# A change to a kernel

A Trainium2 kernel in Tile for eight cores. Each change is traced through the code before it is run; then its result is given, and at the end why.

## The reference

~~~python
import numpy as np
import jax
import jax.numpy as jnp
def _softmax(x, axis=-1):
    return jax.nn.softmax(x, axis=axis)
def _gelu(x):
    return jax.nn.gelu(x, approximate=True)
def _silu(x):
    return jax.nn.silu(x)
def _sigmoid(x):
    return jax.nn.sigmoid(x)
def _layernorm(x, axis=-1, eps=1e-05):
    m = jnp.mean(x, axis=axis, keepdims=True)
    v = jnp.var(x, axis=axis, keepdims=True)
    return (x - m) / jnp.sqrt(v + eps)
def _scatter_add(tgt, idx, src, axis=0):
    return tgt.at[idx].add(src)
def _segment_sum(src, seg, n):
    return jax.ops.segment_sum(src, seg, n)
kernel_name = 'mk_seq_preln_d1_jaxref_r8_d7b363'
def setup_float32(seed: int=0):
    np.random.seed(seed)
    _w = jnp.asarray
    def _L0_attn_setup():
        import jax, jax.numpy as jnp
        import numpy as np
        NUM_HEADS = 16
        DIM = 128
        key = jax.random.key(0)
        kx, kwq, kbq, kwk, kbk = jax.random.split(key, 5)
        B, N, C = (2, 256, DIM)
        s = 1.0 / np.sqrt(C)
        return {'x': jax.random.normal(kx, (B, N, C), dtype=jnp.float32), 'Wq': jax.random.normal(kwq, (C, C), dtype=jnp.float32) * s, 'bq': jax.random.normal(kbq, (C,), dtype=jnp.float32) * 0.01, 'Wk': jax.random.normal(kwk, (C, C), dtype=jnp.float32) * s, 'bk': jax.random.normal(kbk, (C,), dtype=jnp.float32) * 0.01}
    _L0_attn_in = _L0_attn_setup()
    def _L0_ffn_setup():
        import jax, jax.numpy as jnp
        import numpy as np
        D_MODEL = 128
        N_EXPERTS = 8
        TOP_K = 2
        FFN_HIDDEN = 4 * D_MODEL
        key = jax.random.key(0)
        ks = jax.random.split(key, 6)
        def xavier(k, shape):
            fan_in, fan_out = (shape[-2], shape[-1])
            lim = jnp.sqrt(6.0 / (fan_in + fan_out))
            return jax.random.uniform(k, shape, jnp.float32, -lim, lim)
        x = jax.random.normal(ks[0], (4, 256, D_MODEL), jnp.float32)
        w_gate = xavier(ks[1], (N_EXPERTS, D_MODEL))
        W1 = xavier(ks[2], (N_EXPERTS, D_MODEL, FFN_HIDDEN))
        b1 = jnp.zeros((N_EXPERTS, FFN_HIDDEN), jnp.float32)
        W2 = xavier(ks[3], (N_EXPERTS, FFN_HIDDEN, D_MODEL))
        b2 = jnp.zeros((N_EXPERTS, D_MODEL), jnp.float32)
        return {'x': x, 'w_gate': w_gate, 'W1': W1, 'b1': b1, 'W2': W2, 'b2': b2}
    _L0_ffn_in = _L0_ffn_setup()
    _d = {'L0_attn_x': _L0_attn_in['x'], 'L0_attn_Wq': _L0_attn_in['Wq'], 'L0_attn_bq': _L0_attn_in['bq'], 'L0_attn_Wk': _L0_attn_in['Wk'], 'L0_attn_bk': _L0_attn_in['bk'], 'L0_ffn_w_gate': _L0_ffn_in['w_gate'], 'L0_ffn_W1': _L0_ffn_in['W1'], 'L0_ffn_b1': _L0_ffn_in['b1'], 'L0_ffn_W2': _L0_ffn_in['W2'], 'L0_ffn_b2': _L0_ffn_in['b2']}
    _x0 = _d['L0_attn_x']
    _d['L0_attn_x'] = jax.random.normal(jax.random.fold_in(jax.random.key(0), 1), (4, 512, 128), dtype=_x0.dtype)
    del _x0
    return _d
def reference_float32(L0_attn_x, L0_attn_Wq, L0_attn_bq, L0_attn_Wk, L0_attn_bk, L0_ffn_w_gate, L0_ffn_W1, L0_ffn_b1, L0_ffn_W2, L0_ffn_b2):
    def _L0_attn_ref(x, Wq, bq, Wk, bk):
        import jax, jax.numpy as jnp
        import numpy as np
        NUM_HEADS = 16
        DIM = 128
        B, N, C = x.shape
        H = NUM_HEADS
        Dh = C // H
        q = (x @ Wq + bq).reshape(B, N, H, Dh).transpose(0, 2, 1, 3)
        k = (x @ Wk + bk).reshape(B, N, H, Dh).transpose(0, 2, 1, 3)
        v = k
        scale = C ** (-0.5)
        attn = jnp.einsum('bhnd,bhmd->bhnm', q, k) * scale
        attn = jax.nn.softmax(attn, axis=-1)
        out = jnp.einsum('bhnm,bhmd->bhnd', attn, v)
        return out.transpose(0, 2, 1, 3).reshape(B, N, C)
    def _L0_ffn_ref(x, w_gate, W1, b1, W2, b2):
        import jax, jax.numpy as jnp
        import numpy as np
        D_MODEL = 128
        N_EXPERTS = 8
        TOP_K = 2
        FFN_HIDDEN = 4 * D_MODEL
        B, S, D = x.shape
        flat_x = x.reshape(-1, D)
        gate = jax.nn.softmax(flat_x @ w_gate.T, axis=-1)
        topk_scores, topk_idx = jax.lax.top_k(gate, TOP_K)
        cw = (jax.nn.one_hot(topk_idx, N_EXPERTS, dtype=flat_x.dtype) * topk_scores[..., None]).sum(axis=1)
        h = jax.nn.gelu(jnp.einsum('td,edh->teh', flat_x, W1) + b1, approximate=False)
        y = jnp.einsum('teh,ehd->ted', h, W2) + b2
        out = jnp.einsum('ted,te->td', y, cw)
        return out.reshape(B, S, D)
    x = L0_attn_x
    x = x + _L0_attn_ref(_layernorm(x, axis=-1), L0_attn_Wq, L0_attn_bq, L0_attn_Wk, L0_attn_bk)
    x = x + _L0_ffn_ref(_layernorm(x, axis=-1), L0_ffn_w_gate, L0_ffn_W1, L0_ffn_b1, L0_ffn_W2, L0_ffn_b2)
    return x
_drawn_inputs = setup_float32
def setup_float32(seed=0):
    import zlib
    import numpy as np
    out = dict(_drawn_inputs(seed))
    spreads = {'L0_ffn_b1': (0.0, 0.1), 'L0_ffn_b2': (0.0, 0.1)}
    factors = {'L0_attn_bq': 37.686, 'L0_attn_bk': 3.684}
    for name, (base, spread) in spreads.items():
        noise = np.random.default_rng([zlib.crc32(name.encode()), seed]).standard_normal(out[name].shape)
        drawn = base * np.exp(spread * noise) if base else spread * noise
        out[name] = jnp.asarray(drawn.astype(out[name].dtype))
    for name, factor in factors.items():
        out[name] = (out[name] * factor).astype(out[name].dtype)
    return out
def setup_inputs():
    return {k: jnp.asarray(v).astype(jnp.bfloat16) for k, v in setup_float32(0).items()}
def reference(**inputs):
    out = reference_float32(**{k: v.astype(jnp.float32) for k, v in inputs.items()})
    return jax.tree.map(lambda v: v.astype(jnp.bfloat16), out)
~~~

## The kernel

This version passes the check below.

~~~python
import numpy as np
import ml_dtypes
from concourse import mybir, bass
AF = mybir.ActivationFunctionType
ALU = mybir.AluOpType
AX = mybir.AxisListType
ET = mybir.EngineType
BF = mybir.dt.bfloat16
F32 = mybir.dt.float32
SCALE = 128.0 ** -0.5
SAFE = 60.0
EPS = 1e-5
def input_shard_spec():
    return {"L0_attn_x": (("core_a", "core_b"), None, None)}
def kernel(tc, ins, outs):
    nc = tc.nc
    out = outs[0]
    with (
        tc.sbuf_pool(name="cst", bufs=1) as cst,
        tc.sbuf_pool(name="wk", bufs=2) as wk,
        tc.sbuf_pool(name="wkp", bufs=4) as wkp,
        tc.sbuf_pool(name="wkg", bufs=8) as wkg,
        tc.psum_pool(name="ps_s", bufs=2) as ps_s,
        tc.psum_pool(name="ps_a", bufs=2) as ps_a,
        tc.psum_pool(name="ps_m", bufs=2) as ps_m,
    ):
        everyA = cst.tile([128, 8, 128], BF, name="everyA")
        everyB = cst.tile([128, 8, 128], BF, name="everyB")
        mineA = cst.tile([128, 128], BF, name="mineA")
        mineB = cst.tile([128, 128], BF, name="mineB")
        with tc.manual_schedule(engines={ET.PE, ET.Activation, ET.DVE, ET.Pool, ET.SP}):
            dsrc = cst.tile([128, 128], BF, name="dsrc")
            nc.vector.memset(dsrc[:], 1.0)
            ones = dsrc
            epst = cst.tile([128, 1], F32, name="epst")
            nc.vector.memset(epst[:], EPS)
            mhalf = cst.tile([128, 1], F32, name="mhalf")
            nc.vector.memset(mhalf[:], -0.5)
            brow = cst.tile([128, 2, 128], BF, name="brow")
            nc.vector.memset(brow[:], 0.0)
            esc = cst.tile([128, 1], F32, name="esc")
            nc.vector.memset(esc[:], SCALE)
            bqm = cst.tile([128, 544], BF, name="bqm")
            nc.vector.memset(bqm[:], 0.0)
            wqm = cst.tile([128, 544], BF, name="wqm")
            nc.vector.memset(wqm[:], 0.0)
            sel = cst.tile([128, 128], BF, name="sel")
            nc.vector.memset(sel[:], 0.0)
            nc.vector.memset(sel[0:1, :], 1.0)
            half = nc.vector.snap(nc.vector.partition_id() % 2)
            x_sb = cst.tile([128, 2, 2, 128], BF, name="x_sb")
            nc.sync.dma_start(out=x_sb[:], in_=ins["L0_attn_x"][0].rearrange("(h p t) d -> p h t d", h=2, t=2))
            wkq = cst.tile([128, 2, 128], BF, name="wkq")
            c_dr = nc.inline_tensor(np.eye(128, dtype=np.float32).astype(ml_dtypes.bfloat16), name="c_ident")
            ident = cst.tile([128, 128], BF, name="ident")
            nc.sync.dma_start(out=ident[:], in_=c_dr[:, :])
            bkr = brow[:, 0, :]
            nc.sync.dma_start(out=brow[0:1, 1, :], in_=ins["L0_attn_bq"][:].unsqueeze(0))
            nc.sync.dma_start(out=brow[0:1, 0, :], in_=ins["L0_attn_bk"][:].unsqueeze(0))
            nc.sync.dma_start(out=wkq[:, 1, :], in_=ins["L0_attn_Wq"][:, :])
            nc.scalar.preload_act_table_set("natural_log_exp_and_others")
            nc.sync.dma_start(out=wkq[:, 0, :], in_=ins["L0_attn_Wk"][:, :])
            wg = cst.tile([8, 128], BF, name="wg")
            nc.sync.dma_start(out=wg[:], in_=ins["L0_ffn_w_gate"][:, :])
            b2t = cst.tile([8, 128], BF, name="b2t")
            nc.sync.dma_start(out=b2t[:], in_=ins["L0_ffn_b2"][:, :])
            w1 = cst.tile([128, 8, 512], BF, name="w1")
            w1b = cst.tile([128, 8, 512], BF, name="w1b")
            nc.sync.dma_start(out=w1[0:1, :, :], in_=ins["L0_ffn_b1"][:, :].unsqueeze(0))
            for e in (0, 4):
                nc.sync.dma_start(out=w1[1:128, e:e + 4, :], in_=ins["L0_ffn_W1"][e:e + 4, 1:128, :].rearrange("e d h -> d e h"))
                nc.sync.dma_start(out=w1b[1:128, e:e + 4, :], in_=ins["L0_ffn_W1"][e:e + 4, 0, :].unsqueeze(0).to_broadcast([127, 4, 512]))
            w1p = cst.tile([128, 8, 512], BF, name="w1p")
            w2 = cst.tile([128, 8, 4, 128], BF, name="w2")
            nc.sync.dma_start(out=w2[:], in_=ins["L0_ffn_W2"].rearrange("e (c p) d -> p e c d", c=4))
            kT = cst.tile([128, 4, 128], BF, name="kT")
            vaug = cst.tile([128, 4, 16, 10], BF, name="vaug")
            qm = cst.tile([128, 2, 4, 128], BF, name="qm")
            xown = cst.tile([128, 2, 128], F32, name="xown")
            def diag(a):
                return a.rearrange("p (j s) -> p j s", s=136)[:, :, 0:128].rearrange("p j (g c) -> p j g c", c=32)[:, :, :, 0:8]
            nc.gpsimd.memset(vaug[:, :, :, 8:10], 1.0)
            nc.gpsimd.tensor_copy(diag(bqm[0:1, :]), brow[0:1, 1, :].rearrange("p (g j d) -> p j g d", g=4, j=4))
            nc.gpsimd.tensor_copy(diag(wqm[:]), wkq[:, 1, :].rearrange("p (g j d) -> p j g d", g=4, j=4))
            nc.gpsimd.memset(w1b[0:1, :, :], 0.0)
            def xs_v(i):
                return x_sb[:, bass.ds(half if i < 2 else 1 - half, 1), i % 2, :].squeeze(1)
            def dummy(o, n, start=False):
                while n > 0:
                    m = min(n, 512)
                    w = o.shape[-1]
                    m = min(m, w)
                    if m > 128:
                        m -= m % 128
                        nc.tensor.matmul(o[:, 0:m], lhsT=dsrc[:], rhs=dsrc[:].unsqueeze(1).to_broadcast([128, m // 128, 128]),
                                         start=start, stop=True, skip_group_check=True)
                    else:
                        nc.tensor.matmul(o[:, 0:m], lhsT=dsrc[:], rhs=dsrc[:, 0:m], start=start, stop=True, skip_group_check=True)
                    n -= m
            def dummy_ct(o, n):
                for cg in range(4):
                    nc.tensor.matmul(o[32 * cg:32 * cg + 32, 0:n], lhsT=dsrc[:, 0:32],
                                     rhs=dsrc[:, 0:64].unsqueeze(1).to_broadcast([128, n // 64, 64]), start=True, stop=True, skip_group_check=True)
            st = cst.tile([128, 4, 6], F32, name="st")
            mv = cst.tile([128, 4, 2], F32, name="mv")
            lg = cst.tile([128, 4], F32, name="lg")
            rs = cst.tile([128, 4], F32, name="rs")
            xn = cst.tile([128, 4, 128], BF, name="xn")
            xnT = cst.tile([128, 4, 128], BF, name="xnT")
            wup = ps_s.tile([128, 1024], F32, name="s")
            dummy(wup[:, 0:512], 3200, True)
            nc.vector.bn_stats(st[:, 0, :], xs_v(0))
            nc.vector.bn_stats(st[:, 1, :], xs_v(1))
            nc.vector.bn_aggr(mv[:, 0, :], st[:, 0, :])
            nc.scalar.activation(lg[:, 0:1], mv[:, 0, 1:2], AF.Ln, bias=epst[:])
            nc.scalar.activation(rs[:, 0:1], lg[:, 0:1], AF.Exp, scale=-0.5)
            nc.vector.bn_stats(st[:, 2, :], xs_v(2))
            nc.vector.bn_stats(st[:, 3, :], xs_v(3))
            for i in range(1, 4):
                nc.vector.bn_aggr(mv[:, i, :], st[:, i, :])
            nc.scalar.activation(lg[:, 1:4], mv[:, 1:4, 1], AF.Ln, bias=epst[:])
            nc.scalar.activation(rs[:, 1:4], lg[:, 1:4], AF.Exp, scale=-0.5)
            def norm(i):
                nc.vector.tensor_scalar(xn[:, i, :], xs_v(i), mv[:, i, 0:1], rs[:, i:i + 1], op0=ALU.subtract, op1=ALU.mult)
            norm(0)
            def q_proj(pq, j, js, t):
                nc.tensor.matmul(pq[:, j, :], lhsT=wqm[:, 128 * js:128 * js + 128], rhs=xnT[:, t, :],
                                 start=False, stop=True, skip_group_check=True)
            def q_bias(pq, j, js):
                nc.tensor.matmul(pq[:, j, :], lhsT=bqm[:, 128 * js:128 * js + 128], rhs=ones[:],
                                 start=(j == 0), stop=False, skip_group_check=True)
            pq = [ps_a.tile([128, 2, 128], F32, name="acc") for _ in range(2)]
            for b in range(2):
                for j in range(2):
                    q_bias(pq[b], j, 2 * b + j)
            pk = ps_m.tile([128, 2, 128], F32, name="m")
            nc.tensor.matmul(pk[:, 0, :], lhsT=bkr, rhs=ones[:], start=True, stop=False, skip_group_check=True)
            dummy(wup[:, 0:512], 128, True)
            pt0 = ps_m.tile([128, 128], BF, name="m")
            nc.tensor.transpose(pt0[:], xn[:, 0, :], ident[:])
            nc.vector.tensor_copy(xnT[:, 0, :], pt0[:])
            dummy(wup[:, 0:512], 384, True)
            nc.tensor.matmul(pk[:, 0, :], lhsT=wkq[:, 0, :], rhs=xnT[:, 0, :], start=False, stop=True, skip_group_check=True)
            for b in range(2):
                for j in range(2):
                    q_proj(pq[b], j, 2 * b + j, 0)
            norm(1)
            nc.scalar.activation(kT[:, 0, :], pk[:, 0, :], AF.Copy)
            nc.vector.tensor_copy(qm[:, 0, 0:2, :], pq[0][:])
            nc.scalar.activation(qm[:, 0, 2:4, :], pq[1][:], AF.Copy)
            def tile_T(i, n):
                pt = ps_m.tile([128, n, 128], BF, name="m")
                for k in range(n):
                    nc.tensor.transpose(pt[:, k, :], xn[:, i + k, :], ident[:])
                nc.vector.tensor_copy(xnT[:, i:i + n, :], pt[:])
            def tile_K(i, n):
                p = ps_m.tile([128, n, 128], F32, name="m")
                pf = p[:].rearrange("p a b -> p (a b)")
                nc.tensor.matmul(p[:], lhsT=bkr, rhs=ones[:].unsqueeze(1).to_broadcast([128, n, 128]), start=True, stop=False, skip_group_check=True)
                nc.tensor.matmul(pf, lhsT=wkq[:, 0, :], rhs=xnT[:, i:i + n, :].rearrange("p a b -> p (a b)"), start=False, stop=True, skip_group_check=True)
                nc.vector.tensor_copy(kT[:, i:i + n, :], p[:])
            def tile_V(i):
                p = ps_m.tile([128, 128], F32, name="m")
                nc.tensor.matmul(p[:], lhsT=ones[:], rhs=bkr, start=True, stop=False, skip_group_check=True)
                nc.tensor.matmul(p[:], lhsT=xnT[:, i, :], rhs=wkq[:, 0, :], start=False, stop=True, skip_group_check=True)
                nc.vector.tensor_copy(vaug[:, i, :, 0:8], p[:].rearrange("p (h d) -> p h d", d=8))
            def q_B(half_):
                p = ps_m.tile([128, 2, 128], F32, name="m")
                for j in range(2):
                    q_bias(p, j, 2 * half_ + j)
                for j in range(2):
                    q_proj(p, j, 2 * half_ + j, 1)
                nc.vector.tensor_copy(qm[:, 1, 2 * half_:2 * half_ + 2, :], p[:])
            tri = cst.tile([128, 8, 8], F32, name="tri")
            en = cst.tile([128, 8], F32, name="en")
            wg0 = cst.tile([128, 8], F32, name="wg0")
            wgT = cst.tile([128, 8], BF, name="wgT")
            def late_const():
                pt = ps_m.tile([128, 8], BF, name="m")
                nc.tensor.transpose(pt[:], wg[:], ident[0:8, 0:8])
                nc.vector.tensor_copy(wgT[:], pt[:])
            def late_pool():
                nc.gpsimd.memset(tri[:], 0.0)
                for e in range(1, 8):
                    nc.gpsimd.memset(tri[:, e, 0:e], 1.0)
                nc.gpsimd.memset(en[:], float(np.exp(1.0)))
            def late_const2():
                pt = ps_m.tile([128, 8], F32, name="m")
                nc.tensor.matmul(pt[:], lhsT=sel[:], rhs=wgT[:], start=True, stop=True, skip_group_check=True)
                nc.vector.tensor_copy(wg0[:], pt[:])
                nc.vector.memset(wgT[0:1, :], 0.0)
                for t in range(2):
                    nc.vector.memset(xn2c[t][:, 0:1], 1.0)
            xn2c = [cst.tile([128, 128], BF, name="xn2c%d" % t) for t in range(2)]
            POOL_E = (0, 1, 4, 5, 6, 7)
            def prep(e):
                eng = nc.gpsimd if e in POOL_E else nc.vector
                eng.tensor_tensor(out=w1p[:, e, :], in0=w1[:, e, :], in1=w1b[:, e, :], op=ALU.subtract)
            def own_x():
                nc.vector.tensor_copy(xown[:, 0, :], xs_v(0))
                nc.vector.tensor_copy(xown[:, 1, :], xs_v(1))
            batches = [(t, kc, gp) for t in range(2) for kc in range(4) for gp in range(2)]
            DUMMY = {0: 256, 1: 256, 2: 256, 5: 448, 6: 448, 7: 192, 8: 192, 9: 448, 10: 448, 11: 384}
            stiles, ptiles, av, avd = {}, {}, {}, {}
            FB = 8
            def emit_S(i):
                t, kc, gp = batches[i]
                stiles[i] = ps_s.tile([128, 2, 4, 128], F32, name="s")
                mm_S(i)
            def mm_S(i):
                t, kc, gp = batches[i]
                s = stiles[i]
                for g2 in range(2):
                    g = 2 * gp + g2
                    nc.tensor.matmul(s[:, g2, :, :], lhsT=kT[32 * g:32 * g + 32, kc, :], rhs=qm[32 * g:32 * g + 32, t, :, :],
                                     start=True, stop=True, skip_group_check=True)
            def emit_exp(i):
                s = stiles[i]
                p = wkp.tile([128, 8, 128], BF, name="p")
                nc.scalar.activation(p[:], s[:].rearrange("p a b c -> p (a b) c"), AF.Exp, scale=(esc[:] if i > FB else SCALE))
                ptiles[i] = p
            xy = [None, None]
            def av_init(f):
                xy[f] = ps_a.tile([128, 2, 2, 128], F32, name="acc")
                nc.vector.memset(xy[f][:], 0.0)
            def emit_AV(i):
                t, kc, gp = batches[i]
                p = ptiles[i]
                for hh in range(8):
                    cg, j = hh % 4, hh // 4
                    nc.tensor.matmul(xy[gp][32 * cg:32 * cg + 9, t, j, :], lhsT=vaug[:, kc, 8 * gp + 4 * j + cg, 0:9], rhs=p[:, hh, :],
                                     start=False, stop=(kc == 3), skip_group_check=True)
            R = {}
            avs, avt = {}, {}
            def av_copy(t, f):
                if f == 0:
                    avs[t] = wk.tile([128, 4, 128], BF, name="avs")
                nc.vector.tensor_copy(avs[t][:, 2 * f:2 * f + 2, :], xy[f][:, t])
            def av_T(t, f):
                if f == 0:
                    avt[t] = ps_m.tile([128, 4, 128], BF, name="m")
                for j in range(2):
                    nc.tensor.transpose(avt[t][:, 2 * f + j, :], avs[t][:, 2 * f + j, :], ident[:])
            def av_TB():
                avt[1] = ps_m.tile([128, 4, 128], F32, name="m")
                for j in range(4):
                    nc.tensor.matmul(avt[1][:, j, :], lhsT=avs[1][:, j, :], rhs=ident[:], start=(j == 0), stop=False, skip_group_check=True)
            def emit_AVd(i):
                t, kc, gp = batches[i]
                p = ptiles[i]
                for hh in range(8):
                    cg, j = hh % 4, hh // 4
                    nc.tensor.matmul(avt[1][:, 2 * gp + j, 32 * cg:32 * cg + 9], lhsT=p[:, hh, :], rhs=vaug[:, kc, 8 * gp + hh, 0:9],
                                     start=False, stop=True, skip_group_check=True)
            def resid(t):
                x2t = wk.tile([128, 128], F32, name="x2")
                R[t] = {"x2": x2t}
                src = avt[t][:].rearrange("p j (g c) -> p j g c", c=32)
                rc = wk.tile([128, 4, 4], F32, name="rc")
                nc.vector.reciprocal(rc[:], src[:, :, :, 8])
                nc.vector.tensor_tensor(out=x2t[:].rearrange("p (j g c) -> p j g c", j=4, g=4), in0=src[:, :, :, 0:8],
                                        in1=rc[:].unsqueeze(3).to_broadcast([128, 4, 4, 8]), op=ALU.mult)
                nc.vector.tensor_tensor(out=x2t[:], in0=x2t[:], in1=xown[:, t, :], op=ALU.add)
            def ln2_a(t):
                r = R[t]
                st2 = wk.tile([128, 6], F32, name="st2")
                mv2 = wk.tile([128, 2], F32, name="mv2")
                nc.vector.bn_stats(st2[:], r["x2"][:])
                nc.vector.bn_aggr(mv2[:], st2[:])
                rs2 = wk.tile([128, 1], F32, name="rs2")
                ve2 = wk.tile([128, 1], F32, name="ve2")
                nc.vector.tensor_scalar(ve2[:], mv2[:, 1:2], EPS, None, op0=ALU.add)
                nc.gpsimd.tensor_tensor(out=rs2[:], in0=ve2[:], in1=mhalf[:], op=ALU.pow)
                r["mv"], r["rs"] = mv2, rs2
            def ln2_b(t):
                r = R[t]
                r["xn"] = xn2c[t]
                nc.vector.tensor_scalar(xn2c[t][:, 1:128], r["x2"][:, 1:128], r["mv"][:, 0:1], r["rs"][:], op0=ALU.subtract, op1=ALU.mult)
            def xT(t):
                r = R[t]
                p = ps_m.tile([128, 128], BF, name="m")
                nc.tensor.transpose(p[:], r["xn"][:], ident[:])
                r["xT"] = wk.tile([128, 128], BF, name="xn2T")
                nc.vector.tensor_copy(r["xT"][:], p[:])
            def gate_x0(t):
                r = R[t]
                x0 = wk.tile([128, 1], F32, name="x0")
                nc.vector.tensor_scalar(x0[:], r["x2"][:, 0:1], r["mv"][:, 0:1], r["rs"][:], op0=ALU.subtract, op1=ALU.mult)
                r["x0"] = x0
            def gate_pe(t):
                r = R[t]
                r["lgp"] = ps_m.tile([128, 8], F32, name="m")
                nc.tensor.matmul(r["lgp"][:], lhsT=r["xT"][:], rhs=wgT[:], start=True, stop=True, skip_group_check=True)
            def gate_lg(t):
                r = R[t]
                lg2 = wk.tile([128, 8], F32, name="lg2")
                nc.vector.scalar_tensor_tensor(out=lg2[:], in0=wg0[:], scalar=r["x0"][:], in1=r["lgp"][:], op0=ALU.mult, op1=ALU.add)
                mx = wk.tile([128, 1], F32, name="mx")
                nc.vector.reduce_max(mx[:], lg2[:], axis=AX.X)
                ls = wk.tile([128, 8], F32, name="ls")
                nc.vector.tensor_scalar(ls[:], lg2[:], mx[:], None, op0=ALU.subtract)
                ex = wk.tile([128, 8], F32, name="ex")
                nc.gpsimd.tensor_tensor(out=ex[:], in0=en[:], in1=ls[:], op=ALU.pow)
                r["lg"], r["ex"] = lg2, ex
            def gate_rank(t):
                r = R[t]
                e = nc.vector
                lj = r["lg"][:].unsqueeze(1).to_broadcast([128, 8, 8])
                le = r["lg"][:].unsqueeze(2).to_broadcast([128, 8, 8])
                gt = wk.tile([128, 8, 8], F32, name="gt")
                nc.vector.tensor_tensor(out=gt[:], in0=lj, in1=le, op=ALU.is_gt)
                eq = wk.tile([128, 8, 8], F32, name="eq")
                nc.vector.tensor_tensor(out=eq[:], in0=lj, in1=le, op=ALU.is_equal)
                e.tensor_tensor(out=eq[:], in0=eq[:], in1=tri[:], op=ALU.mult)
                e.tensor_tensor(out=gt[:], in0=gt[:], in1=eq[:], op=ALU.add)
                r["gt"] = gt
            def gate_w1(t):
                r = R[t]
                rk = wk.tile([128, 8], F32, name="rk")
                nc.vector.reduce_sum(rk[:], r["gt"][:], axis=AX.X)
                r["rk"] = rk
                sm = wk.tile([128, 1], F32, name="sm")
                nc.vector.reduce_sum(sm[:], r["ex"][:], axis=AX.X)
                rsm = wk.tile([128, 1], F32, name="rsm")
                nc.vector.reciprocal(rsm[:], sm[:])
                r["rsm"] = rsm
            def gate_w2(t):
                r = R[t]
                cw = wk.tile([128, 8], F32, name="cw")
                nc.vector.tensor_scalar(cw[:], r["rk"][:], 1.5, r["rsm"][:], op0=ALU.is_lt, op1=ALU.mult)
                nc.vector.tensor_tensor(out=cw[:], in0=cw[:], in1=r["ex"][:], op=ALU.mult)
                cwb = wk.tile([128, 8], BF, name="cwb")
                nc.gpsimd.tensor_copy(cwb[:], cw[:])
                r["cw"], r["cwb"] = cw, cwb
            def gate_b2a(t):
                r = R[t]
                pc = ps_m.tile([8, 128], BF, name="m")
                nc.tensor.transpose(pc[:], r["cwb"][:], ident[:])
                r["cwT"] = wk.tile([8, 128], BF, name="cwT")
                nc.vector.tensor_copy(r["cwT"][:], pc[:])
            def gate_b2b(t):
                r = R[t]
                r["pb"] = ps_m.tile([128, 128], F32, name="m")
                nc.tensor.matmul(r["pb"][:], lhsT=r["cwT"][:], rhs=b2t[:], start=True, stop=True, skip_group_check=True)
            def comb_b2(t):
                nacc = wk.tile([128, 128], F32, name="accs0")
                nc.vector.tensor_tensor(out=nacc[:], in0=acc[t][0], in1=R[t]["pb"][:], op=ALU.add)
                acc[t][0] = nacc[:]
            def w1_main(h, e, x2T):
                for c in range(4):
                    nc.tensor.matmul(h[:, c, :], lhsT=w1p[:, e, 128 * c:128 * c + 128], rhs=x2T[:],
                                     start=(c == 0), stop=True, skip_group_check=True)
            hA = cst.tile([128, 8, 4, 128], BF, name="hA")
            preh = {}
            def preA(e):
                preA_pe(e)
                preA_dve(e)
            def preA_pe(e):
                h = ps_m.tile([128, 4, 128], F32, name="m")
                w1_main(h, e, R[0]["xT"])
                preh[e] = h
            def preA_dve(e):
                h = preh[e]
                nc.vector.tensor_copy(hA[:, e, :, :], h[:])
            hB = {}
            def w1_q(t, q):
                h = ps_s.tile([128, 2, 4, 128], F32, name="s")
                for e2 in range(2):
                    w1_main(h[:, e2], 2 * q + e2, R[t]["xT"])
                hB[t, q] = h
            def D(n):
                dm = ps_m.tile([128, 512], F32, name="m")
                dummy_ct(dm[:], n)
            kmx = cst.tile([128, 1], F32, name="kmx")
            qmx = cst.tile([128, 3], F32, name="qmx")
            def absmax(dst, src):
                nc.vector.tensor_reduce(dst, src, axis=AX.XY, op=ALU.max, apply_absolute_value=True)
            flag = cst.tile([1, 1], mybir.dt.int32, name="flag")
            fl = {}
            def flag_a():
                ok = wk.tile([128, 3], BF, name="ok")
                nc.vector.tensor_scalar(ok[:], qmx[:], kmx[:], SAFE / (8.0 * SCALE), op0=ALU.mult, op1=ALU.is_le)
                fl["ok"] = ok
            def flag_b():
                pf = ps_m.tile([1, 1], F32, name="m")
                for k in range(3):
                    nc.tensor.matmul(pf[:], lhsT=fl["ok"][:, k:k + 1], rhs=ones[:, 0:1], start=(k == 0), stop=(k == 2), skip_group_check=True)
                nc.vector.tensor_scalar(flag[:], pf[:], 383.5, None, op0=ALU.is_lt)
            def fallback(pend_p):
                v = nc.values_load(flag[:], engines=[ET.PE, ET.DVE, ET.Pool], min_val=0, max_val=1)
                with tc.If(v != 0):
                    ebase = cst.tile([128, 4, 128], F32, name="ebase")
                    nc.vector.memset(ebase[:], float(np.exp(1.0)))
                    hmask = cst.tile([40, 4], F32, name="hmask")
                    nc.vector.reduce_sum(hmask[:], ident[0:40, 0:40].rearrange("p (j s) -> p j s", s=10), axis=AX.X)
                    mrow = cst.tile([128, 128], BF, name="mrow")
                    nc.vector.memset(mrow[:], 0.0)
                    mT = cst.tile([128, 2, 128], BF, name="mT")
                    for t in range(2):
                        for h in range(16):
                            rows = slice(32 * (h // 4), 32 * (h // 4) + 32)
                            sp = ps_m.tile([128, 4, 128], F32, name="m")
                            nc.tensor.matmul(sp[:], lhsT=qm[rows, t, h % 4, :], rhs=kT[rows, :, :], start=True, stop=True, skip_group_check=True)
                            nc.vector.reduce_max(mrow[:, 32 + h:33 + h], sp[:], axis=AX.XY)
                        mp = ps_m.tile([128, 128], BF, name="m")
                        nc.tensor.transpose(mp[:], mrow[:], ident[:])
                        nc.vector.tensor_scalar(mT[:, t, :], mp[:], -1.0, None, op0=ALU.mult)
                    kx = cst.tile([64, 4, 128], BF, name="kx")
                    nc.vector.memset(kx[:], 1.0)
                    for g in range(4):
                        rows = slice(32 * g, 32 * g + 32)
                        nc.vector.tensor_copy(kx[0:32], kT[rows])
                        for t in range(2):
                            rx = wk.tile([64, 4, 128], BF, name="rx")
                            nc.vector.tensor_copy(rx[0:32], qm[rows, t])
                            nc.vector.tensor_tensor(out=rx[32:64], in0=mT[32:64, t, :].unsqueeze(1).to_broadcast([32, 4, 128]),
                                                    in1=ident[32:64, 32 + 4 * g:36 + 4 * g].unsqueeze(2).to_broadcast([32, 4, 128]), op=ALU.mult)
                            fa = xy[0][0:40].rearrange("p a b c -> p (a b) c")
                            for kc in range(4):
                                sp = ps_m.tile([128, 4, 128], F32, name="m")
                                nc.tensor.matmul(sp[:], lhsT=kx[:, kc, :], rhs=rx[:], start=True, stop=True, skip_group_check=True)
                                fs = wk.tile([128, 4, 128], F32, name="fs")
                                nc.vector.tensor_scalar(fs[:], sp[:], SCALE, None, op0=ALU.mult)
                                fp = wk.tile([128, 4, 128], BF, name="fp")
                                nc.gpsimd.tensor_tensor(out=fp[:], in0=ebase[:], in1=fs[:], op=ALU.pow)
                                nc.tensor.matmul(fa, lhsT=vaug[:, kc, 4 * g:4 * g + 4, :], rhs=fp[:], start=(kc == 0), stop=(kc == 3), skip_group_check=True)
                            fb = wk.tile([40, 4, 128], F32, name="fb")
                            nc.vector.tensor_tensor(out=fb[:], in0=fa, in1=hmask[:].unsqueeze(2).to_broadcast([40, 4, 128]), op=ALU.mult)
                            fc = wk.tile([40, 128], BF, name="fc")
                            with nc.allow_low_precision(reason="one nonzero term per sum"):
                                nc.vector.tensor_reduce(fc[:], fb[:].rearrange("p j q -> p q j"), axis=AX.X, op=ALU.add)
                            ft = ps_m.tile([128, 40], BF, name="m")
                            nc.tensor.transpose(ft[:], fc[:], ident[0:40, 0:40])
                            fd = ft[:].rearrange("p (j s) -> p j s", s=10)
                            fr = wk.tile([128, 4], F32, name="fr")
                            nc.vector.reciprocal(fr[:], fd[:, :, 8])
                            fo = wk.tile([128, 4, 8], F32, name="fo")
                            nc.vector.tensor_tensor(out=fo[:], in0=fd[:, :, 0:8], in1=fr[:].unsqueeze(2).to_broadcast([128, 4, 8]), op=ALU.mult)
                            xo = xown[:, t, 32 * g:32 * g + 32].rearrange("p (j c) -> p j c", c=8)
                            nc.vector.tensor_tensor(out=xo, in0=xo, in1=fo[:], op=ALU.add)
                    nc.vector.memset(esc[:], 0.0)
                    nc.vector.memset(vaug[:, :, :, 0:8], 0.0)
                    for i in pend_p:
                        nc.vector.memset(ptiles[i][:], 1.0)
                    nc.vector.tensor_scalar(xown[:, 0, :], xown[:, 0, :], 1.0, None, op0=ALU.subtract)
                    for f in range(2):
                        for t in range(2):
                            nc.vector.memset(xy[f][:, t], 1.0 - t)
            tile_T(1, 1)
            dummy(wup[:, 0:512], 1152, True)
            emit_S(0)
            emit_S(1)
            emit_exp(0)
            norm(2)
            norm(3)
            av_init(0)
            tile_K(1, 1)
            tile_T(2, 2)
            av_init(1)
            tile_K(2, 2)
            steps = {
                2: [lambda: tile_V(0), lambda: absmax(kmx[:], kT[:]), lambda: absmax(qmx[:, 0:1], qm[:, 0])],
                3: [late_pool, lambda: prep(0), lambda: prep(1), lambda: prep(4), lambda: prep(5), lambda: emit_AV(0), lambda: q_B(0), lambda: tile_V(1), lambda: absmax(qmx[:, 1:2], qm[:, 1, 0:2])],
                4: [lambda: emit_AV(1), lambda: q_B(1), lambda: tile_V(2), lambda: absmax(qmx[:, 2:3], qm[:, 1, 2:4]), flag_a],
                5: [lambda: emit_AV(2), lambda: D(256), own_x],
                6: [lambda: emit_AV(3), lambda: D(256), flag_b, lambda: tile_V(3), lambda: prep(2)],
                7: [lambda: emit_AV(4), lambda: D(448), late_const],
                8: [lambda: emit_AV(5), lambda: emit_AV(6), lambda: D(320)],
                9: [lambda: emit_AV(7), lambda: D(384), lambda: fallback([8]), lambda: av_copy(0, 0), lambda: av_copy(0, 1), late_const2],
                10: [lambda: av_T(0, 0), lambda: av_T(0, 1), lambda: resid(0), lambda: ln2_a(0), lambda: prep(6), lambda: prep(7), lambda: emit_AV(8), lambda: D(256)],
                11: [lambda: emit_AV(9), lambda: D(448), lambda: prep(3)],
                12: [lambda: ln2_b(0), lambda: emit_AV(10), lambda: D(448)],
                13: [lambda: emit_AV(11), lambda: xT(0), lambda: D(256)],
                14: [lambda: emit_AV(12), lambda: gate_pe(0), lambda: preA_pe(0), lambda: av_copy(1, 0), lambda: gate_x0(0), lambda: gate_lg(0), lambda: preA_dve(0)],
                15: [lambda: emit_AV(13), lambda: av_copy(1, 1), lambda: preA(1), lambda: gate_rank(0)],
            }
            for i in range(2, 16):
                emit_exp(i - 1)
                emit_S(i)
                for f in steps[i]:
                    f()
            emit_exp(15)
            w1_q(0, 2)
            av_TB()
            emit_AVd(14)
            emit_AVd(15)
            nc.scalar.preload_act_table(AF.Gelu)
            resid(1)
            ln2_a(1)
            gate_w1(0)
            ln2_b(1)
            gate_w2(0)
            y, acc, gel, cnt = {}, {}, {}, [0]
            def gelu_later(t, q):
                return lambda: gelu(t, q)
            def gelu(t, q):
                g = wkg.tile([128, 2, 4, 128], BF, name="ge")
                src = hA[:, 2 * q:2 * q + 2, :, :] if (t == 0 and q == 0) else hB[t, q][:]
                nc.scalar.activation(g[:], src, AF.Gelu)
                gel[t, q] = g
            def w2_q(t, q, split=False):
                g = gel[t, q]
                if split:
                    ya = ps_a.tile([128, 128], F32, name="acc")
                    yb = ps_m.tile([128, 128], F32, name="m")
                    y[t, q] = [ya[:], yb[:]]
                else:
                    pool, nm = ((ps_a, "acc"), (ps_a, "acc"), (ps_m, "m"))[cnt[0] % 3]
                    cnt[0] += 1
                    yt = pool.tile([128, 2, 128], F32, name=nm)
                    y[t, q] = [yt[:, 0, :], yt[:, 1, :]]
                for e2 in range(2):
                    for c in range(4):
                        nc.tensor.matmul(y[t, q][e2], lhsT=g[:, e2, c, :], rhs=w2[:, 2 * q + e2, c, :],
                                         start=((split or e2 == 0) and c == 0), stop=(c == 3), skip_group_check=True)
            def stt(t, q, e2, in1, dst):
                sc = R[t]["cw"][:, 2 * q + e2:2 * q + e2 + 1]
                if in1 is None:
                    nc.vector.tensor_scalar(dst, y[t, q][e2], sc, None, op0=ALU.mult)
                else:
                    nc.vector.scalar_tensor_tensor(out=dst, in0=y[t, q][e2], scalar=sc, in1=in1, op0=ALU.mult, op1=ALU.add)
            def comb(t, q):
                a = acc.setdefault(t, [R[t]["x2"][:], None])
                for e2 in range(2):
                    n = wk.tile([128, 128], F32, name="accs%d" % e2)
                    stt(t, q, e2, a[e2], n[:])
                    a[e2] = n[:]
            def merge(t, mine):
                a = acc[t]
                nc.vector.tensor_tensor(out=mine[:], in0=a[0], in1=a[1], op=ALU.add)
            w1_q(0, 3)
            gelu(0, 2)
            gelu(0, 3)
            w1_q(0, 1)
            gelu(0, 1)
            gelu(0, 0)
            w2_q(0, 2)
            w2_q(0, 3)
            xT(1)
            gate_pe(1)
            gate_x0(1)
            gate_lg(1)
            w1_q(1, 0)
            gelu(1, 0)
            comb(0, 2)
            comb(0, 3)
            w1_q(1, 1)
            gelu(1, 1)
            gate_rank(1)
            w2_q(0, 1)
            gate_b2a(0)
            w2_q(0, 0)
            comb(0, 1)
            gate_b2b(0)
            w1_q(1, 2)
            gelu(1, 2)
            comb_b2(0)
            comb(0, 0)
            merge(0, mineA)
            gate_w1(1)
            gate_w2(1)
            w1_q(1, 3)
            gelu(1, 3)
            w2_q(1, 0)
            gate_b2a(1)
            comb(1, 0)
            w2_q(1, 1)
            gate_b2b(1)
            comb(1, 1)
            comb_b2(1)
            w2_q(1, 2)
            comb(1, 2)
            w2_q(1, 3, True)
            comb(1, 3)
            merge(1, mineB)
        ov = out.rearrange("b (h p t) d -> p (b h) t d", h=2, t=2)
        for t, (mn, ev) in enumerate(((mineA, everyA), (mineB, everyB))):
            with tc.collective(replica_groups=[list(range(8))], shared_outs=[ev[:]], sems=1) as cc:
                (recv,) = cc.sems
                cc.remote_dma_broadcast_einops(ev[:], mn[:], remote_sem=recv, repeat="R p f -> S p R f")
                cc.wait_inc(recv, 16, acquire=[ev[:]])
            nc.sync.dma_start(out=ov[:, :, t, :], in_=ev[:])
~~~

## The check

Each version is built for the chip and then run in the instruction-level simulator with its race detector on. The run must end, and the outputs must be finite and agree with the reference within bounds. A version can fail by a data race, a semaphore race, a deadlock, NaN or inf, wrong values, a read of memory that it has not written, or a refusal by the build. The simulator fills memory that was never written with NaN and refuses most reads of bytes that still belong to an earlier tile. Tile gives a tile its slot at its first write; tiles of one tag take their slots in the order in which the code first writes them, while other ready work may be reordered; a deadlock over slots is found when the kernel is built. The race detector takes semaphore waits and drains, with what follows from them, as order. Queue order serves between TensorE's matmuls and transposes, except in the row-tile case below; on another engine it does not order a compute instruction's write after an earlier compute instruction's read, whatever the distance. It also counts as data races, when nothing orders them, two engines on one PSUM bank and 32-partition quadrant, reads included; two matmuls from different row tiles of one tiling mode into one bank and quadrant; and two Pool instructions in which different Q7 cores both read or both write the same 16 partitions, the cores being counted from each operand's start partition. A wait on an engine's compute instruction covers its earlier compute instructions. Most reads of SBUF or PSUM bytes last written under another tensor's name are refused, padding included.

## Change 1, to the kernel above

~~~diff
--- before.py
+++ after.py
@@ -62,8 +62,7 @@
             nc.sync.dma_start(out=wkq[:, 0, :], in_=ins["L0_attn_Wk"][:, :])
             wg = cst.tile([8, 128], BF, name="wg")
             nc.sync.dma_start(out=wg[:], in_=ins["L0_ffn_w_gate"][:, :])
-            b2t = cst.tile([8, 128], BF, name="b2t")
-            nc.sync.dma_start(out=b2t[:], in_=ins["L0_ffn_b2"][:, :])
+            b2w = cst.tile([128, 8, 128], BF, name="b2w")
             w1 = cst.tile([128, 8, 512], BF, name="w1")
             w1b = cst.tile([128, 8, 512], BF, name="w1b")
             nc.sync.dma_start(out=w1[0:1, :, :], in_=ins["L0_ffn_b1"][:, :].unsqueeze(0))
@@ -73,6 +72,7 @@
             w1p = cst.tile([128, 8, 512], BF, name="w1p")
             w2 = cst.tile([128, 8, 4, 128], BF, name="w2")
             nc.sync.dma_start(out=w2[:], in_=ins["L0_ffn_W2"].rearrange("e (c p) d -> p e c d", c=4))
+            nc.sync.dma_start(out=b2w[0:1, :, :], in_=ins["L0_ffn_b2"][:, :].unsqueeze(0))
             kT = cst.tile([128, 4, 128], BF, name="kT")
             vaug = cst.tile([128, 4, 16, 10], BF, name="vaug")
             qm = cst.tile([128, 2, 4, 128], BF, name="qm")
@@ -83,6 +83,7 @@
             nc.gpsimd.tensor_copy(diag(bqm[0:1, :]), brow[0:1, 1, :].rearrange("p (g j d) -> p j g d", g=4, j=4))
             nc.gpsimd.tensor_copy(diag(wqm[:]), wkq[:, 1, :].rearrange("p (g j d) -> p j g d", g=4, j=4))
             nc.gpsimd.memset(w1b[0:1, :, :], 0.0)
+            nc.gpsimd.memset(b2w[:], 0.0)
             def xs_v(i):
                 return x_sb[:, bass.ds(half if i < 2 else 1 - half, 1), i % 2, :].squeeze(1)
             def dummy(o, n, start=False):
@@ -171,7 +172,7 @@
                 for j in range(2):
                     q_proj(p, j, 2 * half_ + j, 1)
                 nc.vector.tensor_copy(qm[:, 1, 2 * half_:2 * half_ + 2, :], p[:])
-            tri = cst.tile([128, 8, 8], F32, name="tri")
+            pert = cst.tile([128, 8], F32, name="pert")
             en = cst.tile([128, 8], F32, name="en")
             wg0 = cst.tile([128, 8], F32, name="wg0")
             wgT = cst.tile([128, 8], BF, name="wgT")
@@ -180,9 +181,8 @@
                 nc.tensor.transpose(pt[:], wg[:], ident[0:8, 0:8])
                 nc.vector.tensor_copy(wgT[:], pt[:])
             def late_pool():
-                nc.gpsimd.memset(tri[:], 0.0)
-                for e in range(1, 8):
-                    nc.gpsimd.memset(tri[:, e, 0:e], 1.0)
+                for e in range(8):
+                    nc.gpsimd.memset(pert[:, e:e + 1], 1.0 - e * 2.0 ** -22)
                 nc.gpsimd.memset(en[:], float(np.exp(1.0)))
             def late_const2():
                 pt = ps_m.tile([128, 8], F32, name="m")
@@ -217,7 +217,7 @@
             def emit_exp(i):
                 s = stiles[i]
                 p = wkp.tile([128, 8, 128], BF, name="p")
-                nc.scalar.activation(p[:], s[:].rearrange("p a b c -> p (a b) c"), AF.Exp, scale=(esc[:] if i > FB else SCALE))
+                nc.scalar.activation(p[:], s[:].rearrange("p a b c -> p (a b) c"), AF.Exp, scale=(esc[:] if i == FB + 1 else SCALE))
                 ptiles[i] = p
             xy = [None, None]
             def av_init(f):
@@ -285,7 +285,8 @@
             def gate_x0(t):
                 r = R[t]
                 x0 = wk.tile([128, 1], F32, name="x0")
-                nc.vector.tensor_scalar(x0[:], r["x2"][:, 0:1], r["mv"][:, 0:1], r["rs"][:], op0=ALU.subtract, op1=ALU.mult)
+                nc.gpsimd.tensor_tensor(out=x0[:], in0=r["x2"][:, 0:1], in1=r["mv"][:, 0:1], op=ALU.subtract)
+                nc.gpsimd.tensor_tensor(out=x0[:], in0=x0[:], in1=r["rs"][:], op=ALU.mult)
                 r["x0"] = x0
             def gate_pe(t):
                 r = R[t]
@@ -298,54 +299,25 @@
                 mx = wk.tile([128, 1], F32, name="mx")
                 nc.vector.reduce_max(mx[:], lg2[:], axis=AX.X)
                 ls = wk.tile([128, 8], F32, name="ls")
-                nc.vector.tensor_scalar(ls[:], lg2[:], mx[:], None, op0=ALU.subtract)
+                nc.gpsimd.tensor_tensor(out=ls[:], in0=lg2[:], in1=mx[:].to_broadcast([128, 8]), op=ALU.subtract)
                 ex = wk.tile([128, 8], F32, name="ex")
                 nc.gpsimd.tensor_tensor(out=ex[:], in0=en[:], in1=ls[:], op=ALU.pow)
-                r["lg"], r["ex"] = lg2, ex
-            def gate_rank(t):
-                r = R[t]
-                e = nc.vector
-                lj = r["lg"][:].unsqueeze(1).to_broadcast([128, 8, 8])
-                le = r["lg"][:].unsqueeze(2).to_broadcast([128, 8, 8])
-                gt = wk.tile([128, 8, 8], F32, name="gt")
-                nc.vector.tensor_tensor(out=gt[:], in0=lj, in1=le, op=ALU.is_gt)
-                eq = wk.tile([128, 8, 8], F32, name="eq")
-                nc.vector.tensor_tensor(out=eq[:], in0=lj, in1=le, op=ALU.is_equal)
-                e.tensor_tensor(out=eq[:], in0=eq[:], in1=tri[:], op=ALU.mult)
-                e.tensor_tensor(out=gt[:], in0=gt[:], in1=eq[:], op=ALU.add)
-                r["gt"] = gt
-            def gate_w1(t):
-                r = R[t]
-                rk = wk.tile([128, 8], F32, name="rk")
-                nc.vector.reduce_sum(rk[:], r["gt"][:], axis=AX.X)
-                r["rk"] = rk
+                exq = wk.tile([128, 8], F32, name="exq")
+                nc.gpsimd.tensor_tensor(out=exq[:], in0=ex[:], in1=pert[:], op=ALU.mult)
+                r["ex"], r["exq"] = ex, exq
+            def gate_w(t):
+                r = R[t]
                 sm = wk.tile([128, 1], F32, name="sm")
                 nc.vector.reduce_sum(sm[:], r["ex"][:], axis=AX.X)
+                m8 = wk.tile([128, 8], F32, name="m8")
+                nc.vector.max(m8[:], r["exq"][:])
                 rsm = wk.tile([128, 1], F32, name="rsm")
                 nc.vector.reciprocal(rsm[:], sm[:])
-                r["rsm"] = rsm
-            def gate_w2(t):
-                r = R[t]
                 cw = wk.tile([128, 8], F32, name="cw")
-                nc.vector.tensor_scalar(cw[:], r["rk"][:], 1.5, r["rsm"][:], op0=ALU.is_lt, op1=ALU.mult)
-                nc.vector.tensor_tensor(out=cw[:], in0=cw[:], in1=r["ex"][:], op=ALU.mult)
-                cwb = wk.tile([128, 8], BF, name="cwb")
-                nc.gpsimd.tensor_copy(cwb[:], cw[:])
-                r["cw"], r["cwb"] = cw, cwb
-            def gate_b2a(t):
-                r = R[t]
-                pc = ps_m.tile([8, 128], BF, name="m")
-                nc.tensor.transpose(pc[:], r["cwb"][:], ident[:])
-                r["cwT"] = wk.tile([8, 128], BF, name="cwT")
-                nc.vector.tensor_copy(r["cwT"][:], pc[:])
-            def gate_b2b(t):
-                r = R[t]
-                r["pb"] = ps_m.tile([128, 128], F32, name="m")
-                nc.tensor.matmul(r["pb"][:], lhsT=r["cwT"][:], rhs=b2t[:], start=True, stop=True, skip_group_check=True)
-            def comb_b2(t):
-                nacc = wk.tile([128, 128], F32, name="accs0")
-                nc.vector.tensor_tensor(out=nacc[:], in0=acc[t][0], in1=R[t]["pb"][:], op=ALU.add)
-                acc[t][0] = nacc[:]
+                nc.vector.scalar_tensor_tensor(out=cw[:], in0=r["exq"][:], scalar=m8[:, 1:2], in1=r["ex"][:], op0=ALU.is_ge, op1=ALU.mult)
+                cw2 = wk.tile([128, 8], F32, name="cw2")
+                nc.vector.tensor_scalar(cw2[:], cw[:], rsm[:], None, op0=ALU.mult)
+                r["cw"] = cw2
             def w1_main(h, e, x2T):
                 for c in range(4):
                     nc.tensor.matmul(h[:, c, :], lhsT=w1p[:, e, 128 * c:128 * c + 128], rhs=x2T[:],
@@ -439,6 +411,7 @@
                             xo = xown[:, t, 32 * g:32 * g + 32].rearrange("p (j c) -> p j c", c=8)
                             nc.vector.tensor_tensor(out=xo, in0=xo, in1=fo[:], op=ALU.add)
                     nc.vector.memset(esc[:], 0.0)
+                    nc.vector.memset(qm[:], 0.0)
                     nc.vector.memset(vaug[:, :, :, 0:8], 0.0)
                     for i in pend_p:
                         nc.vector.memset(ptiles[i][:], 1.0)
@@ -471,8 +444,8 @@
                 11: [lambda: emit_AV(9), lambda: D(448), lambda: prep(3)],
                 12: [lambda: ln2_b(0), lambda: emit_AV(10), lambda: D(448)],
                 13: [lambda: emit_AV(11), lambda: xT(0), lambda: D(256)],
-                14: [lambda: emit_AV(12), lambda: gate_pe(0), lambda: preA_pe(0), lambda: av_copy(1, 0), lambda: gate_x0(0), lambda: gate_lg(0), lambda: preA_dve(0)],
-                15: [lambda: emit_AV(13), lambda: av_copy(1, 1), lambda: preA(1), lambda: gate_rank(0)],
+                14: [lambda: emit_AV(12), lambda: preA_pe(0), lambda: gate_pe(0), lambda: av_copy(1, 0), lambda: gate_x0(0), lambda: preA_dve(0)],
+                15: [lambda: emit_AV(13), lambda: av_copy(1, 1), lambda: gate_lg(0), lambda: preA(1)],
             }
             for i in range(2, 16):
                 emit_exp(i - 1)
@@ -487,9 +460,9 @@
             nc.scalar.preload_act_table(AF.Gelu)
             resid(1)
             ln2_a(1)
-            gate_w1(0)
+            gate_w(0)
             ln2_b(1)
-            gate_w2(0)
+            gate_x0(1)
             y, acc, gel, cnt = {}, {}, {}, [0]
             def gelu_later(t, q):
                 return lambda: gelu(t, q)
@@ -498,7 +471,7 @@
                 src = hA[:, 2 * q:2 * q + 2, :, :] if (t == 0 and q == 0) else hB[t, q][:]
                 nc.scalar.activation(g[:], src, AF.Gelu)
                 gel[t, q] = g
-            def w2_q(t, q, split=False):
+            def w2_gen(t, q, split):
                 g = gel[t, q]
                 if split:
                     ya = ps_a.tile([128, 128], F32, name="acc")
@@ -509,10 +482,26 @@
                     cnt[0] += 1
                     yt = pool.tile([128, 2, 128], F32, name=nm)
                     y[t, q] = [yt[:, 0, :], yt[:, 1, :]]
+                if split:
+                    for e2 in range(2):
+                        nc.tensor.matmul(y[t, q][e2], lhsT=ones[:], rhs=b2w[:, 2 * q + e2, :], start=True, stop=False, skip_group_check=True)
+                else:
+                    nc.tensor.matmul(yt[:], lhsT=ones[:], rhs=b2w[:, 2 * q:2 * q + 2, :], start=True, stop=False, skip_group_check=True)
+                yield
                 for e2 in range(2):
                     for c in range(4):
                         nc.tensor.matmul(y[t, q][e2], lhsT=g[:, e2, c, :], rhs=w2[:, 2 * q + e2, c, :],
-                                         start=((split or e2 == 0) and c == 0), stop=(c == 3), skip_group_check=True)
+                                         start=False, stop=(c == 3), skip_group_check=True)
+                yield
+            wgen = {}
+            def w2_b(t, q, split=False):
+                wgen[t, q] = w2_gen(t, q, split)
+                next(wgen[t, q])
+            def w2_m(t, q):
+                next(wgen[t, q])
+            def w2_q(t, q, split=False):
+                w2_b(t, q, split)
+                w2_m(t, q)
             def stt(t, q, e2, in1, dst):
                 sc = R[t]["cw"][:, 2 * q + e2:2 * q + e2 + 1]
                 if in1 is None:
@@ -531,14 +520,15 @@
             w1_q(0, 3)
             gelu(0, 2)
             gelu(0, 3)
+            w2_b(0, 2)
+            w2_b(0, 3)
             w1_q(0, 1)
             gelu(0, 1)
             gelu(0, 0)
-            w2_q(0, 2)
-            w2_q(0, 3)
+            w2_m(0, 2)
             xT(1)
+            w2_m(0, 3)
             gate_pe(1)
-            gate_x0(1)
             gate_lg(1)
             w1_q(1, 0)
             gelu(1, 0)
@@ -546,28 +536,20 @@
             comb(0, 3)
             w1_q(1, 1)
             gelu(1, 1)
-            gate_rank(1)
             w2_q(0, 1)
-            gate_b2a(0)
-            w2_q(0, 0)
             comb(0, 1)
-            gate_b2b(0)
             w1_q(1, 2)
             gelu(1, 2)
-            comb_b2(0)
+            w2_q(0, 0)
+            gate_w(1)
             comb(0, 0)
             merge(0, mineA)
-            gate_w1(1)
-            gate_w2(1)
             w1_q(1, 3)
             gelu(1, 3)
             w2_q(1, 0)
-            gate_b2a(1)
             comb(1, 0)
             w2_q(1, 1)
-            gate_b2b(1)
             comb(1, 1)
-            comb_b2(1)
             w2_q(1, 2)
             comb(1, 2)
             w2_q(1, 3, True)
~~~

### Trace

1. The hunks, in order.
   - `b2t` [8,128] and its DMA go; `b2w` [128,8,128] BF arrives in `cst`.
   - After the `w2` load: a DMA from `L0_ffn_b2` into `b2w[0:1, :, :]`.
   - After the `w1b[0:1]` memset: `nc.gpsimd.memset(b2w[:], 0.0)`.
   - `tri` becomes `pert` [128,8]; `late_pool` fills it by eight column memsets.
   - `emit_exp`: `esc` only at i == 9.
   - `gate_x0` and the `ls` subtraction move to Pool; `exq` is new.
   - `gate_rank`, `gate_w1`, `gate_w2`, `gate_b2a`, `gate_b2b` and `comb_b2` go; `gate_w` (max8, threshold, scale) comes.
   - Fallback adds `memset(qm[:], 0.0)`.
   - Steps 14 and 15 are reordered; `gate_lg(0)` moves to 15.
   - `w2_q` is split into `w2_b` (bias matmul, tags `acc`/`m`) and `w2_m`.
   - The tail is reordered.

2. `b2w` size: 8·128·2 = 2048 bytes per partition, against 256 removed for `b2t`; several [128,8,8] F32 working tiles also go (`gt`, `eq`, two slots each, 256 bytes a slot, and `tri`). Net growth is under 1 KiB, so no space question arises.

3. Who writes `b2w`, and in which order? The code has `nc.sync.dma_start(out=b2w[0:1, :, :], in_=ins["L0_ffn_b2"][:, :].unsqueeze(0))` right after the `w2` DMA. Further down, after the two `diag` copies, comes `nc.gpsimd.memset(b2w[:], 0.0)`. The memset covers partitions 0 to 127, row 0 included. The dependency tracker sees a write after a write on row 0, so the Pool memset waits for the DMA's completion. No race, and no uninitialised bytes: rows 1 to 127 and row 0 are all written. The last writer of row 0 is the memset. Question: does anything write row 0 again? The remaining uses of `b2w` are the two `rhs=b2w[...]` reads in `w2_gen`. Nothing does. By contrast, `brow` is zeroed by `nc.vector.memset(brow[:], 0.0)` before its two DMAs, and `w1b[0:1]` is zeroed while its DMAs write only `w1b[1:128]`. For `b2w` the order is load, then zero, so row 0 holds 0 on every schedule.

4. What the zeros do. `w2_gen` issues `matmul(yt[:], lhsT=ones[:], rhs=b2w[:, 2 * q:2 * q + 2, :], start=True)`: each output row is the sum over 128 partitions of `b2w`, which should equal b2[e] and here is 0. The eight W2 matmuls then add with `start=False`. The old path that added b2, `gate_b2b` with `comb_b2`, is removed. So the term Σ cw_e·b2_e is missing from every token.

5. Is that term nonzero? `setup_float32` replaces `L0_ffn_b2` with 0.1 × standard normal, `spreads = {... 'L0_ffn_b2': (0.0, 0.1)}`. With top-2 gate weights of roughly 0.3 and 0.2, the missing part is about 0.1·√(0.09+0.04) ≈ 0.036 per element, with peaks above 0.1 where a gate is sharp. The outputs are of order 1, where bf16 rounding is about 0.002 to 0.004. The loss is roughly ten times the rounding and appears everywhere. The bounds are not printed.

6. Pool blocked by the memset? The memset waits for the b2 DMA, behind the large loads on SP. Later Pool work (`late_pool`, `prep`) needs those loads or follows in order; no DMA waits on Pool for a slot. This is a delay, with no cycle.

7. `gate_x0` on Pool: in0 [128,1], in1 [128,1], all SBUF, all start at partition 0, so each Q7 core stays on its own partitions. The second instruction reads what the first wrote; Tile adds the wait. `ls` takes `mx[:].to_broadcast([128, 8])`, legal in SBUF. No PSUM operand reaches Pool.

8. Ranking by `exq = ex * pert`, pert = 1 − e·2⁻²². At e = 7 this is 1 − 7·2⁻²², representable in fp32 (spacing 2⁻²⁴ below 1). `vector.max` on 8 elements gives the descending eight; `m8[:, 1:2]` is the second largest. `is_ge` keeps two experts, and ties are split toward the lower index as `top_k` does. `gate_w` divides by the sum of unperturbed `ex`. This computes the intended weights, up to near ties within 2⁻²⁰.

9. Exp scale after the fallback. Step 9 runs `emit_exp(8)`, `emit_S(9)`, then the fallback. `S(9)` used the old `qm`, and `emit_exp(9)` at i = 9 = FB + 1 reads `esc`, zeroed in the branch, giving 1. `emit_S(10)` and later read `qm` after `memset(qm[:], 0.0)`, so scores are 0 and exp(0·SCALE) = 1. The memset comes after the branch's reads of `qm`. Batch 8 is set by `pend_p`. Closed for taken and untaken branches.

10. PSUM slots. `ps_a` has two: `xy[0]` and `xy[1]`, last read by `av_copy(1, 0)` in step 14 and `av_copy(1, 1)` in step 15. `w2_b(0, 2)` and `w2_b(0, 3)` come later and take them. The rotation gives (0,1) `m`, (0,0) `acc` after `comb(0, 2)`, (1,0) `acc` after `comb(0, 3)`, (1,1) `m`, (1,2) `acc` after `comb(0, 0)`, and the split pair after `comb(1, 0)`. Every release precedes its taker in code order.

11. `ps_m` in steps 14 and 15: `preA_pe(0)` takes one slot, `gate_pe(0)` the other; `preA_dve(0)` frees the first, `gate_lg(0)` the second, then `preA(1)` follows, then `av_TB`. No cycle.

12. Accumulation flags: for a non-split tile one bias matmul covers both halves with `start=True`, clearing the bank's bits and setting them on all 256 columns; the later matmuls add, which the Trainium skill on PSUM states for set bits. Split tiles use two separate banks, each with its own start. The bias matmul is [128,256] fp32, inside one bank.

13. Weighing: races, slots, flags and the fallback close. One fault is certain on every schedule: the memset of `b2w[:]` erases the loaded bias row, so every output should lack its b2 term, finite but off by a few hundredths or more. The only doubt is how loose the bounds are. The forecast is wrong values.

Verdict before the run: it gives wrong values (chance of passing: 9 in 100).

### Result

The version gave wrong values.

~~~text
AssertionError: relative error 5.138778e-02 > 2e-2
assert 0.051387784822722805 < 0.02
~~~

## Trying a fix

Steps 3 to 5 of the trace found this fault: the Pool memset of `b2w[:]` follows the load into `b2w[0:1, :, :]`, so every b2 term is lost. The message's relative error, 0.0514 against the bound 0.02, fits that loss. The zeroing has to precede the load.

~~~diff
--- before.py
+++ after.py
@@ -64,4 +64,5 @@
             nc.sync.dma_start(out=wg[:], in_=ins["L0_ffn_w_gate"][:, :])
             b2w = cst.tile([128, 8, 128], BF, name="b2w")
+            nc.gpsimd.memset(b2w[:], 0.0)
             w1 = cst.tile([128, 8, 512], BF, name="w1")
             w1b = cst.tile([128, 8, 512], BF, name="w1b")
@@ -84,5 +85,4 @@
             nc.gpsimd.tensor_copy(diag(wqm[:]), wkq[:, 1, :].rearrange("p (g j d) -> p j g d", g=4, j=4))
             nc.gpsimd.memset(w1b[0:1, :, :], 0.0)
-            nc.gpsimd.memset(b2w[:], 0.0)
             def xs_v(i):
                 return x_sb[:, bass.ds(half if i < 2 else 1 - half, 1), i % 2, :].squeeze(1)
~~~

The memset becomes Pool's first write and waits for nothing; the b2 load waits for it, then fills row 0 while rows 1 to 127 stay zero. The ones matmul then yields b2[e], which `cw` weights in `comb`. No tile, slot or byte count changes, and the new wait of SP on Pool closes no cycle. The remaining risk is a second numeric fault, in the gate ranking for instance, hidden under the missing term. Chance of passing: 93 in 100.

The patched version passed the check.

The run confirms that zeroing `b2w` before its load ends the wrong values (the patched version was not run on a chip). The patch cures the fault and keeps every part of the change. The load on SP now waits for Pool's memset, where before the memset waited for the load: the one order is reversed. The two edits are one move.

## Why change 1 failed

The rule is from the code: where a load and a memset overlap, Tile orders them as written, and the last ordered writer decides the bytes. A chip would be harmed too, since the memset waits for the load there as well (not run). Before the change, `b2t` was loaded and never zeroed, and its eight rows were all read; `brow` is zeroed ahead of its loads.

The trace in hindsight. Step 3 decided it by naming the memset as the last writer of row 0; step 4 showed that nothing else adds b2.

Step 8 has one wrong number: "up to near ties within 2⁻²⁰". `pert` spans 1 to 1 − 7·2⁻²², so experts 0 and 7 can swap at a relative gap up to about 7·2⁻²² = 1.75·2⁻²⁰, about 1.7e-6. Its "`is_ge` keeps two experts" also fails at a near tie that rounds to equal `exq` values at the threshold: a third is then kept.

Step 5 rested on guessed gate weights and noted the bounds unprinted; the message settles that doubt. That the patched version passes with the same `pert`, Pool operations, `exq` threshold and split `w2_b`/`w2_m` agrees with steps 7, 8 and 10 to 12 in the simulator, apart from those points of step 8; the result does not say whether the fallback branch of step 9 was taken.

To carry over. When a load and a memset cover the same bytes of a tile, check which is written last: Tile orders the overlapping writes in code order, so a later memset erases the load without any race.
